# A change to a kernel

A Trainium2 kernel in Tile. Each change is traced through the code before it is run; then its result is given, and at the end why.

## The inputs

From the reference program:

~~~python
kernel_name = 'mk_conv_preact_d2_conv_nchw32_4fd965'
def setup_inputs(seed: int = 0):
    np.random.seed(seed)
    _w = jnp.asarray
    def _rec_inputs():
        import jax
        import jax.numpy as jnp
        _gk = jax.random.key(seed)
        x = -0.00033 + 1 * jax.random.normal(jax.random.fold_in(_gk, 1), (8, 32, 252, 252), jnp.float32)
        return x
    x = _rec_inputs()
    def _L0_conv_setup():
        import jax, jax.numpy as jnp
        import numpy as np
        key = jax.random.key(seed)
        k1, k2 = jax.random.split(key)
        x = jax.random.normal(k1, (8, 32, 252, 252), dtype=jnp.float32)
        weight = jax.random.normal(k2, (32, 32, 5, 5), dtype=jnp.float32)
        return {'x': x, 'weight': weight}
    _L0_conv_all = _L0_conv_setup()
    _L0_conv_in = {k: v for k, v in _L0_conv_all.items() if k in ('weight', )}
    del _L0_conv_all
    def _L1_conv_setup():
        import jax, jax.numpy as jnp
        import numpy as np
        key = jax.random.key(seed)
        k1, k2 = jax.random.split(key)
        x = jax.random.normal(k1, (8, 32, 252, 252), dtype=jnp.float32)
        weight = jax.random.normal(k2, (32, 32, 5, 5), dtype=jnp.float32)
        return {'x': x, 'weight': weight}
    _L1_conv_all = _L1_conv_setup()
    _L1_conv_in = {k: v for k, v in _L1_conv_all.items() if k in ('weight', )}
    del _L1_conv_all
    return {
        "x": x,
        "L0_conv_weight": _L0_conv_in["weight"],
        "L1_conv_weight": _L1_conv_in["weight"],
    }
~~~

## The kernel

This version passes the check below.

~~~python
from contextlib import ExitStack
import concourse.bass as bass
import concourse.tile as tile
from concourse import mybir
from concourse.masks import make_identity
from concourse._compat import with_exitstack
F32 = mybir.dt.float32
BF16 = mybir.dt.bfloat16
AF = mybir.ActivationFunctionType
ALU = mybir.AluOpType
AX = mybir.AxisListType
E = mybir.EngineType
P = 128
Q = 32
EPS = 1e-5
SLOT = 15.3
@with_exitstack
def tile_conv_preact_x2(ctx: ExitStack, tc: tile.TileContext, x: bass.AP, w0: bass.AP, w1: bass.AP, out: bass.AP):
    nc = tc.nc
    B, C, H, W = x.shape
    K = w0.shape[1]
    assert (C, K, H, W) == (32, 5, 252, 252)
    NB = H // 2
    NT = 4
    ROWS = 4 * NT
    NCH = 8
    WIN = (NB + 2, NB + 3)
    WOUT = (NB, NB + 1)
    WMAX = WIN[1]
    NPIX = NB * NB
    PIECE = 1134
    NPIECE = NPIX // PIECE
    NU = 6 * 3 * P
    const = ctx.enter_context(tc.tile_pool(name="const", bufs=1))
    xpool = ctx.enter_context(tc.tile_pool(name="xpool", bufs=2))
    spool = ctx.enter_context(tc.tile_pool(name="spool", bufs=2))
    ypool = ctx.enter_context(tc.tile_pool(name="ypool", bufs=9))
    tpool = ctx.enter_context(tc.tile_pool(name="tpool", bufs=5))
    vpool = ctx.enter_context(tc.tile_pool(name="vpool", bufs=1))
    cpool = ctx.enter_context(tc.tile_pool(name="cpool", bufs=2))
    wpool = ctx.enter_context(tc.tile_pool(name="wpool", bufs=3))
    opool = ctx.enter_context(tc.tile_pool(name="opool", bufs=2))
    small = ctx.enter_context(tc.tile_pool(name="small", bufs=2))
    dram = ctx.enter_context(tc.tile_pool(name="dram", bufs=1, space=bass.MemoryType.DRAM))
    psum = ctx.enter_context(tc.tile_pool(name="psum", bufs=4, space=bass.MemoryType.PSUM))
    V, A, G, T, S = nc.vector, nc.scalar, nc.gpsimd, nc.tensor, nc.sync
    stt = V.scalar_tensor_tensor
    table = []
    def at(t: float, fn, *args, **kw):
        table.append((t, len(table), fn, args, kw))
    def ps_tile(name: str):
        return psum.tile([P, 2, 512], F32, tag="ps", name=name)
    def quad(cp: int, rp: int) -> slice:
        q = 2 * cp + rp
        return slice(q * Q, (q + 1) * Q)
    quads = [(cp, rp) for cp in range(2) for rp in range(2)]
    halves = [slice(0, 64), slice(64, 128)]
    def runs(rows):
        got = []
        for i, r in enumerate(rows):
            if got and r == got[-1][1] + 2 * got[-1][2]:
                got[-1][2] += 1
            else:
                got.append([i, r, 1])
        return got
    def image_row(r: int) -> int:
        if r < 0:
            return -r if r == -1 else 0
        return {252: 250, 253: 249, 254: 2, 255: 3, 256: 3}.get(r, r)
    xs, xtail = {}, {}
    def load(b: int, c: int, lo: int, n: int):
        if lo == ROWS:
            xtail[b] = small.tile([P, 2, 256], F32, tag="xtail", name=f"xtail_{b}")
        elif lo == 0:
            xs[b, c] = xpool.tile([P, ROWS, 256], F32, tag="xs", name=f"xs_{b}_{c}")
        t = xtail[b] if lo == ROWS else xs[b, c][:, lo : lo + n]
        q0 = c * ROWS + lo
        for cp, rp in quads[: 2 if once(b, c) else 4]:
            rows = [image_row(2 * (q0 + i) - 3 + rp) for i in range(n)]
            for i, r, m in runs(rows):
                S.dma_start(t[quad(cp, rp), i : i + m, 1 - cp : 1 - cp + W], x[b, :, r : r + 2 * m - 1 : 2, :])
    def borders(b: int, c: int, lo: int, n: int):
        t = xtail[b] if lo == ROWS else xs[b, c][:, lo : lo + n]
        G.tensor_copy(t[0:64, :, 0:255:254], t[0:64, :, 2:251:248])
        if once(b, c):
            G.tensor_copy(t[0:64, :, 253:254], t[0:64, :, 251:252])
            G.tensor_copy(t[0:64, :, 255:256], t[0:64, :, 3:4])
        else:
            G.tensor_copy(t[64:128, :, 252:253], t[64:128, :, 250:251])
            G.tensor_copy(t[64:128, :, 254:255], t[64:128, :, 2:3])
    def even_columns(b: int, c: int, lo: int, n: int):
        t = xs[b, c][:, lo : lo + n]
        A.copy(t[64:128, :, 0:256:2], t[0:64, :, 1:256:2])
    def once(b: int, c: int) -> bool:
        return b == 0 and c < 3
    def parts(b: int, c: int):
        if b == 0 and c < 3:
            return (((0, ROWS),), ((0, 2), (2, 14)), ((0, 2), (2, 14)))[c]
        return ((0, ROWS),) + (((ROWS, 2),) if c == NCH - 1 else ())
    ident = const.tile([P, P], F32, tag="ident", name="ident")
    member = const.tile([P, C // 2], F32, tag="member", name="member")
    member2 = const.tile([P, C // 2], F32, tag="member2", name="member2")
    avg = {}
    coef = const.tile([P, 5], F32, tag="coef", name="coef")
    eye = const.tile([P, Q], F32, tag="eye", name="eye")
    resid = const.tile([P, 6, Q], F32, tag="resid", name="resid")
    def matrices():
        avg_yy = const.tile([P, 4, C // 2, 2], F32, tag="avg_yy", name="avg_yy")
        avg_sy = const.tile([P, 4, C // 2, 2], F32, tag="avg_sy", name="avg_sy")
        avg_ss = const.tile([P, C // 2, 8], F32, tag="avg_ss", name="avg_ss")
        V.tensor_reduce(member, ident.rearrange("p (g j) -> p g j", j=8), axis=AX.X, op=ALU.add)
        for q in range(4):
            for e in range(2):
                G.tensor_scalar(avg_sy[:, q, :, e], member, 1.0 / 8, None, ALU.mult)
        for j in range(8):
            G.tensor_scalar(avg_ss[:, :, j], member, 1.0 / 8, None, ALU.mult)
        V.tensor_reduce(member2, ident.rearrange("p (q g e) -> p g q e", q=4, e=2), axis=AX.XY, op=ALU.add)
        for q in range(4):
            for e in range(2):
                G.tensor_scalar(avg_yy[:, q, :, e], member2, 1.0 / 8, None, ALU.mult)
        avg["yy"] = avg_yy.rearrange("p q g e -> p (q g e)")
        avg["sy"] = avg_sy.rearrange("p q g e -> p (q g e)")
        avg["ss"] = avg_ss.rearrange("p g j -> p (g j)")
        for i, v in enumerate((1.0, -3.0, 3.0, 6.0, -1.0)):
            V.memset(coef[:, i : i + 1], v)
    GR = ((0.25, -1 / 6, -1 / 6, 1 / 24, 1 / 24, 0.0), (0.0, -1 / 6, 1 / 6, 1 / 12, -1 / 12, 0.0))
    def residual():
        V.tensor_reduce(eye, ident.rearrange("p (q o) -> p o q", o=Q), axis=AX.X, op=ALU.add)
        for cp, rp in quads:
            for k in range(6):
                G.tensor_scalar(resid[quad(cp, rp), k, :], eye[quad(cp, rp), :], GR[1 - rp][k], None, ALU.mult)
    stats, norm = {}, {}
    def begin_sums(b: int, l: int):
        n = (NPIECE, NCH)[l]
        stats[b, l] = (
            small.tile([P, 2, n], F32, tag=f"acc{l}", name=f"acc_{b}_{l}"),
            small.tile([P, 1], F32, tag=f"negk{l}", name=f"negk_{b}_{l}"),
        )
    def first_sum(b: int, l: int, i: int, n: int, src, junk, reduce: bool = False):
        if i == 0:
            begin_sums(b, l)
        acc, negk = stats[b, l]
        if reduce:
            V.tensor_reduce(acc[:, 0, i : i + 1], src, axis=AX.X, op=ALU.add)
        else:
            A.activation(junk, src, AF.Identity, accum_out=acc[:, 0, i : i + 1])
        if i == 0:
            V.tensor_scalar(negk, acc[:, 0, 0:1], -1.0 / n, None, ALU.mult)
    def second_sum(b: int, l: int, i: int, src, junk):
        acc, negk = stats[b, l]
        A.activation(junk, src, AF.Square, bias=negk, accum_out=acc[:, 1, i : i + 1])
    pieces = {}
    def load_piece(b: int, i: int):
        src = x[b].rearrange("ch h w -> (ch h w)").rearrange("(p n) -> p n", p=P)
        if b == 0:
            t = ypool.tile([P, PIECE], F32, tag="y", name=f"st_{b}_{i}")
        else:
            t = spool.tile([P, PIECE], F32, tag="st", name=f"st_{b}_{i}")
        S.dma_start(t, src[:, i * PIECE : (i + 1) * PIECE])
        pieces[b, i] = t
    def piece_sums(b: int, i: int, reduce: bool = False):
        t = pieces.pop((b, i))
        first_sum(b, 0, i, PIECE, t, t, reduce)
        second_sum(b, 0, i, t, t)
    SUMMED = (0, 3, 6, 8, 10, 12)
    OTHERS = tuple(i for i in range(NPIECE) if i not in SUMMED)
    bn = const.tile([P, 3 * len(OTHERS), 6], F32, tag="bn", name="bn")
    def first_sums(i: int):
        t = pieces[0, i]
        if i in SUMMED:
            j = SUMMED.index(i)
            junk = vpool.tile([P, PIECE], BF16, tag="junk", name=f"junk_0_{i}")
            first_sum(0, 0, j, PIECE, t, junk)
            second_sum(0, 0, j, t, junk)
        else:
            j, n = OTHERS.index(i), PIECE // 3
            for k in range(3):
                V.bn_stats(bn[:, 3 * j + k, :], t[:, k * n : (k + 1) * n])
    def summed_moments():
        n, f = len(SUMMED) * PIECE, len(SUMMED) / NPIECE
        acc, negk = stats[0, 0]
        tot = tiny("tot", 0, 0, 2)
        V.tensor_reduce(tot, acc[:, :, 0 : len(SUMMED)], axis=AX.X, op=ALU.add)
        mv = tiny("mva", 0, 0, 2)
        V.tensor_scalar(mv, tot, 1.0 / n, None, ALU.mult)
        dk = tiny("dk", 0, 0)
        V.tensor_add(dk, mv[:, 0:1], negk)
        nvar = tiny("nvara", 0, 0)
        stt(nvar, dk, dk, mv[:, 1:2], ALU.mult, ALU.subtract)
        V.tensor_scalar(nvar, nvar, f, None, ALU.mult)
        chain[0, 0] = [mv, nvar]
    def first_mean():
        f = len(OTHERS) / NPIECE
        mva, nvara = chain[0, 0]
        ba = tiny("ba", 0, 0, 2)
        V.bn_aggr(ba, bn)
        diff = tiny("diff", 0, 0)
        V.tensor_sub(diff, ba[:, 0:1], mva[:, 0:1])
        mv = tiny("mv", 0, 0, 2)
        stt(mv[:, 0:1], diff, f, mva[:, 0:1], ALU.mult, ALU.add)
        chain[0, 0] = [mv, nvara, diff, ba]
    def first_variance():
        f = len(OTHERS) / NPIECE
        mv, nvara, diff, ba, pm = chain[0, 0]
        sq = tiny("sq", 0, 0)
        stt(sq, diff, -f * (1 - f), diff, ALU.mult, ALU.mult)
        nvar = tiny("nvar", 0, 0)
        stt(nvar, ba[:, 1:2], -f, nvara, ALU.mult, ALU.add)
        V.tensor_add(nvar, nvar, sq)
        chain[0, 0] = [mv, nvar, pm]
    def root_table():
        t = tiny("std", 0, 0)
        A.activation(t, coef[:, 0:1], AF.Sqrt)
    def tiny(name: str, b: int, l: int, n: int = 1):
        return small.tile([P, n], F32, tag=name, name=f"{name}_{b}_{l}")
    chain = {}
    def moments(b: int, l: int):
        acc, negk = stats.pop((b, l))
        tot = tiny("tot", b, l, 2)
        V.tensor_reduce(tot, acc, axis=AX.X, op=ALU.add)
        mv = tiny("mv", b, l, 2)
        V.tensor_scalar(mv, tot, 1.0 / NPIX, None, ALU.mult)
        dk = tiny("dk", b, l)
        V.tensor_add(dk, mv[:, 0:1], negk)
        nvar = tiny("nvar", b, l)
        stt(nvar, dk, dk, mv[:, 1:2], ALU.mult, ALU.subtract)
        chain[b, l] = [mv, nvar]
    spare = []
    def group_mean(b: int, l: int):
        mv = chain[b, l][0]
        pm = spare[-1][:, 1, 509:511]
        T.matmul(pm[:, 0:1], avg[("ss", "yy")[l]], mv[:, 0:1], start=True, stop=True)
        if l == 0:
            T.matmul(pm[:, 1:2], avg["sy"], mv[:, 0:1], start=True, stop=True)
        chain[b, l].append(pm)
    def deviations(b: int, l: int):
        mv, nvar, pm = chain[b, l]
        n = 2 - l
        mean = tiny("mean", b, l, 2)
        V.tensor_copy(mean[:, 0:n], pm[:, 0:n])
        m = tiny(f"means{l}", b, l, 5)
        V.tensor_scalar(m, coef, mean[:, n - 1 : n], None, ALU.mult)
        dev = tiny("dev", b, l)
        V.tensor_sub(dev, mv[:, 0:1], mean[:, 0:1])
        sq = tiny("sq", b, l)
        stt(sq, dev, dev, nvar, ALU.mult, ALU.subtract)
        norm[b, l] = [None, m]
        chain[b, l] = [sq]
    def group_var(b: int, l: int):
        pv = spare[-1][:, 1, 511:512]
        T.matmul(pv, avg[("sy", "yy")[l]], chain[b, l][0], start=True, stop=True)
        chain[b, l] = [pv]
    def variance(b: int, l: int):
        var = tiny("var", b, l)
        V.tensor_scalar(var, chain[b, l][0], EPS, None, ALU.add)
        std = tiny("std", b, l)
        A.activation(std, var, AF.Sqrt)
        chain[b, l] = [var, std]
    def inverse(b: int, l: int):
        var, std = chain.pop((b, l))
        inv = tiny("inv", b, l)
        V.reciprocal(inv, std)
        fix = tiny("fix", b, l)
        V.tensor_mul(fix, inv, inv)
        V.tensor_mul(fix, fix, var)
        V.tensor_scalar(fix, fix, -0.5, 1.5, ALU.mult, ALU.add)
        rstd = tiny(f"rstd{l}", b, l)
        V.tensor_mul(rstd, inv, fix)
        norm[b, l][0] = rstd
    def finish_stats(b: int, l: int, *times):
        for t, fn in zip(times, (moments, group_mean, deviations, group_var, variance, inverse)):
            at(t, fn, b, l)
    udram, uraw, wraw, scaled = {}, {}, {}, {}
    def load_weights(l: int, eng):
        t = ypool.tile([P, K, K, C], F32, tag="y", name=f"wraw{l}")
        for q in range(4):
            eng.dma_start(t[q * Q : (q + 1) * Q], (w0, w1)[l])
        wraw[l] = t
    def fill_blocks(l: int, blocks, v):
        for cp, rp in quads:
            for cq, rq in quads:
                rr = [i for i in range(3) if 0 <= 2 * i - rp + rq < K]
                cc = [i for i in range(3) if 0 <= 2 * i - cp + cq < K]
                a, e = 2 * rr[0] - rp + rq, 2 * cc[0] - cp + cq
                n, m = len(rr), len(cc)
                to = (2 * cq + rq) * Q
                v.tensor_copy(
                    blocks[quad(cp, rp), rr[0] : rr[0] + n, cc[0] : cc[0] + m, to : to + Q],
                    wraw[l][quad(cp, rp), a : a + 2 * n - 1 : 2, e : e + 2 * m - 1 : 2, :],
                )
                yield
    def first_blocks():
        blocks = wraw["b"] = ypool.tile([P, 3, 3, P], F32, tag="y", name="blocks0")
        G.memset(blocks, 0.0)
        for _ in fill_blocks(0, blocks, G):
            pass
    def first_transform():
        blocks = wraw["b"]
        u = uraw[0] = wpool.tile([P, 6, 3, P], F32, tag="u", name="uraw0")
        g2, g1, g0 = (blocks[:, i] for i in range(3))
        A.activation(u[:, 0], g0, AF.Copy, scale=0.25)
        A.copy(u[:, 5], g2)
        t = vpool.tile([P, 2, 3, P], F32, tag="s", name="g_sums")
        V.tensor_add(t[:, 0], g0, g2)
        V.tensor_add(u[:, 1], t[:, 0], g1)
        V.tensor_sub(u[:, 2], g1, t[:, 0])
        stt(t[:, 1], g2, 4.0, g0, ALU.mult, ALU.add)
        stt(u[:, 3], g1, 2.0, t[:, 1], ALU.mult, ALU.add)
        stt(u[:, 4], g1, -2.0, t[:, 1], ALU.mult, ALU.add)
        for k, f in ((2, 1 / 6), (4, 1 / 24), (1, -1 / 6), (3, 1 / 24)):
            A.activation(u[:, k], u[:, k], AF.Copy, scale=f)
    def transform_weights(l: int, v):
        blocks = ypool.tile([P, 3, 3, P], F32, tag="y", name=f"blocks{l}")
        v.memset(blocks, 0.0)
        yield from fill_blocks(l, blocks, v)
        u = wpool.tile([P, 6, 3, P], F32, tag="u", name=f"uraw{l}")
        g2, g1, g0 = (blocks[:, i] for i in range(3))
        for fn, *args in (
            (v.tensor_scalar, u[:, 0], g0, 0.25, None, ALU.mult),
            (v.tensor_copy, u[:, 5], g2),
            (v.tensor_add, u[:, 3], g0, g2),
            (v.tensor_add, u[:, 1], u[:, 3], g1),
            (v.tensor_scalar, u[:, 1], u[:, 1], -1 / 6, None, ALU.mult),
            (v.tensor_sub, u[:, 2], g1, u[:, 3]),
            (v.tensor_scalar, u[:, 2], u[:, 2], 1 / 6, None, ALU.mult),
            (v.tensor_scalar, g2, g2, 4.0, None, ALU.mult),
            (v.tensor_add, g0, g0, g2),
            (v.tensor_scalar, g1, g1, 2.0, None, ALU.mult),
            (v.tensor_add, u[:, 3], g0, g1),
            (v.tensor_scalar, u[:, 3], u[:, 3], 1 / 24, None, ALU.mult),
            (v.tensor_sub, u[:, 4], g0, g1),
            (v.tensor_scalar, u[:, 4], u[:, 4], 1 / 24, None, ALU.mult),
        ):
            fn(*args)
            yield
        uraw[l] = u
        while True:
            yield
    def keep_weights(l: int):
        d = dram.tile([P, NU], F32, tag=f"ud{l}", name=f"ud{l}")
        A.dma_start(d, uraw[l].rearrange("p k c q -> p (k c q)"))
        udram[l] = d
    def fetch_weights(b: int, l: int):
        u = wpool.tile([P, 6, 3, P], F32, tag="u", name=f"u_{b}_{l}")
        S.dma_start(u.rearrange("p k c q -> p (k c q)"), udram[l])
        scaled[b, l] = u
    def add_residual(eng, u, ks):
        for cp, rp in quads:
            to = (2 * (1 - cp) + (1 - rp)) * Q
            dst = u[quad(cp, rp), ks, 1 + cp, to : to + Q]
            eng.tensor_add(dst, dst, resid[quad(cp, rp), ks])
    def scale_weights(b: int, l: int):
        flat = scaled[b, l].rearrange("p k c q -> p (k c q)")
        A.activation(flat, flat, AF.Copy, scale=norm[b, l][0])
    pairs = (slice(2, 5, 2), slice(1, 4, 2), slice(0, 6, 5))
    def scale_points(b: int, l: int, ks: slice):
        u, f = scaled[b, l], "p k c q -> p k (c q)"
        A.activation(u[:, ks].rearrange(f), u[:, ks].rearrange(f), AF.Copy, scale=norm[b, l][0])
    def first_weights(ks: slice):
        if (0, 0) not in scaled:
            scaled[0, 0] = wpool.tile([P, 6, 3, P], F32, tag="u", name="u_0_0")
        u, f = scaled[0, 0], "p k c q -> p k (c q)"
        dst, src = u[:, ks].rearrange(f), uraw[0][:, ks].rearrange(f)
        if ks.start == 2:
            V.tensor_scalar(dst, src, norm[0, 0][0], None, ALU.mult)
        else:
            A.activation(dst, src, AF.Copy, scale=norm[0, 0][0])
    ts = {}
    ytile, ytail = {}, {}
    def transform(t0: float, b: int, l: int, c: int, late: float = 0):
        wi = WIN[l]
        got = {}
        def differences():
            v = vpool.tile([P, ROWS, wi], F32, tag="v", name=f"v_{b}_{l}_{c}")
            u1 = vpool.tile([P, NT, wi], F32, tag="u1", name=f"u1_{b}_{l}_{c}")
            u2 = vpool.tile([P, NT, wi], F32, tag="u2", name=f"u2_{b}_{l}_{c}")
            if l == 0:
                t = xs.pop((b, c))[:, :, 0:256:2]
                nxt = (xs[b, c + 1] if c + 1 < NCH else xtail[b])[:, :, 0:256:2]
            else:
                t = ytile[b, c]
                nxt = ytile[b, c + 1] if c + 1 < NCH else ytail[b]
            V.tensor_sub(v[:, 0 : ROWS - 2], t[:, 2:ROWS], t[:, 0 : ROWS - 2])
            stt(u1, t[:, 1:ROWS:4], -4.0, t[:, 3:ROWS:4], ALU.mult, ALU.add)
            stt(u2[:, 0 : NT - 1], t[:, 2 : ROWS - 4 : 4], -4.0, t[:, 4:ROWS:4], ALU.mult, ALU.add)
            V.tensor_sub(v[:, ROWS - 2 : ROWS], nxt[:, 0:2], t[:, ROWS - 2 : ROWS])
            stt(u2[:, NT - 1], t[:, ROWS - 2], -4.0, nxt[:, 0], ALU.mult, ALU.add)
            got.update(v=v.rearrange("p (t i) w -> p t i w", i=4), u1=u1, u2=u2)
        def points24():
            t = tpool.tile([P, 2, NT, wi], F32, tag="t", name=f"t24_{b}_{l}_{c}")
            V.tensor_sub(t[:, 0], got["u2"], got["u1"])
            stt(t[:, 1], got["v"][:, :, 1], -2.0, got["v"][:, :, 2], ALU.mult, ALU.add)
            ts[b, l, c] = {0: t}
        def point3():
            t = tpool.tile([P, 2, NT, wi], F32, tag="t", name=f"t13_{b}_{l}_{c}")
            stt(t[:, 1], got["v"][:, :, 1], 2.0, got["v"][:, :, 2], ALU.mult, ALU.add)
            ts[b, l, c][1] = t
        def point1():
            stt(ts[b, l, c][1][:, 0], got["u2"], norm[b, l][1][:, 3:4], got["u1"], ALU.add, ALU.add)
        def points05():
            t = tpool.tile([P, NT, 2, wi], F32, tag="t", name=f"t05_{b}_{l}_{c}")
            stt(t, got["v"][:, :, 0:2], -4.0, got["v"][:, :, 2:4], ALU.mult, ALU.add)
            ts[b, l, c][2] = t
        for dt, fn in ((0, differences), (3.6, points24), (4.9, point3), (5.5 + late, point1), (6.2, points05)):
            at(t0 + dt, fn)
    def conv(t0: float, b: int, l: int, c: int, nth: int):
        wo = WOUT[l]
        n = NT * wo
        got = {}
        def product(k: int):
            which, e = {2: (0, 0), 4: (0, 1), 1: (1, 0), 3: (1, 1), 0: (2, 0), 5: (2, 1)}[k]
            if e == 0:
                got[which] = ps_tile(f"m{which}_{b}_{l}_{c}")
                if which == 0:
                    spare[:] = [got[which]]
            ps, u, t = got[which], scaled[b, l], ts[b, l, c][which]
            rhs = t[:, :, e] if which == 2 else t[:, e]
            dst = ps[:, e, 0:n].rearrange("p (t w) -> p t w", t=NT)
            for i in range(3):
                T.matmul(dst, u[:, k, 2 - i, :], rhs[:, :, i : i + wo], start=(i == 0), stop=(i == 2))
        def rows(a):
            return a.rearrange("p (t w) -> p t w", t=NT)
        def yrow(i: int):
            cols = slice(1, 1 + wo) if l == 0 else slice(0, wo)
            return got["y"][:, i:ROWS:4, cols]
        def evacuate(e: int):
            if e == 0:
                got["d"] = cpool.tile([P, 2, n], F32, tag="d", name=f"d_{b}_{l}_{c}")
            m = norm[b, l][1]
            A.activation(got["d"][:, e], got[0][:, e, 0:n], AF.Identity, bias=m[:, (1, 0)[e] : (2, 1)[e]])
        def sums():
            got["s"] = vpool.tile([P, 2, n], F32, tag="s", name=f"s_{b}_{l}_{c}")
            V.tensor_add(got["s"], got[1][:, :, 0:n], got["d"])
        def differences():
            V.tensor_sub(got["d"], got[1][:, :, 0:n], got["d"])
        def middle():
            s, d = got["s"], got["d"]
            got["y"] = ypool.tile([P, ROWS, (WMAX, wo)[l]], F32, tag="y", name=f"y_{b}_{l}_{c}")
            if l == 0:
                ytile[b, c] = got["y"]
            stt(yrow(1), rows(d[:, 1]), 2.0, rows(d[:, 0]), ALU.mult, ALU.add)
            stt(yrow(2), rows(s[:, 1]), 4.0, rows(s[:, 0]), ALU.mult, ALU.add)
            V.tensor_add(s[:, 0], s[:, 0], s[:, 1])
            stt(d[:, 0], d[:, 1], 8.0, d[:, 0], ALU.mult, ALU.add)
        def outer(e: int):
            src, i = ("s", "d")[e], 3 * e
            stt(yrow(i), rows(got[2][:, e, 0:n]), norm[b, l][1][:, 2 + e : 3 + e], rows(got[src][:, 0]), ALU.add, ALU.add)
        for i, k in enumerate((2, 4, 1, 3, 0, 5)):
            at(t0 + 2.55 * i, product, k)
        at(t0 + 3.5, evacuate, 0)
        at(t0 + 6.2, evacuate, 1)
        at(t0 + 10.2, sums)
        at(t0 + 11.4, differences)
        at(t0 + 12.6, middle)
        at(t0 + SLOT - (2 if (b, l, c) == order[-1] else 0), outer, 0)
        at(t0 + SLOT, outer, 1)
        (keep if l == 0 else store)(t0 + SLOT + 1.5, b, c, got)
    def keep(t0: float, b: int, c: int, got):
        lo, hi = (1 if c == 0 else 0), (ROWS - 1 if c == NCH - 1 else ROWS)
        def stat(which: int):
            src = got["y"][:, lo:hi, 1 : 1 + NB]
            if which == 0:
                got["junk"] = vpool.tile([P, ROWS, NB], BF16, tag="junk", name=f"junk_{b}_{c}")
                first_sum(b, 1, c, (hi - lo) * NB, src, got["junk"][:, lo:hi])
            else:
                second_sum(b, 1, c, src, got["junk"][:, lo:hi])
        def reflect():
            y, copy = got["y"], A.copy
            copy(y[:, :, 0:1], y[:, :, 1:2])
            copy(y[0:64, :, NB + 1 : NB + 2], y[0:64, :, NB : NB + 1])
            copy(y[64:128, :, NB + 1 : NB + 2], y[64:128, :, NB - 1 : NB])
            copy(y[:, :, NB + 2 : NB + 3], y[:, :, 2:3])
            if c == 0:
                copy(y[:, 0, :], y[:, 1, :])
                t = ytail[b] = small.tile([P, 2, WMAX], F32, tag="ytail", name=f"ytail_{b}")
                copy(t, y[:, 2:4, :])
            if c == NCH - 1:
                for cp in range(2):
                    copy(y[quad(cp, 0), ROWS - 1, :], y[quad(cp, 0), ROWS - 2, :])
                    copy(y[quad(cp, 1), ROWS - 1, :], y[quad(cp, 1), ROWS - 3, :])
        at(t0, stat, 0)
        at(t0 + 2.7, stat, 1)
        at(t0 + 5.5, reflect)
    def store_last(t0: float, got):
        def interleave(i: int, n: int, engines):
            for h in range(2):
                if i == 0:
                    got["o", h] = opool.tile([P, 4, 2 * WOUT[1]], F32, tag="o", name=f"o_last_{h}")
                for s in range(2):
                    r = 8 * h + 4 * s + i
                    for cp in range(2):
                        dst, src = got["o", h][halves[s], i : i + n, cp::2], got["y"][halves[cp], r : r + n, :]
                        eng = engines[(4 * h + 2 * s + cp) % len(engines)]
                        (eng.copy if eng is A else eng.tensor_copy)(dst, src)
        def send(i: int, n: int):
            for h in range(2):
                for s in range(2):
                    for rp in range(2):
                        r = 2 * ((NCH - 1) * ROWS + 8 * h + 4 * s + i) - 1 + rp
                        m = min(n, (H + 1 - r) // 2)
                        if m > 0:
                            q = 2 * s + rp
                            S.dma_start(
                                out[B - 1, :, r : r + 2 * m - 1 : 2, :],
                                got["o", h][q * Q : (q + 1) * Q, i : i + m, 1 : 1 + W],
                            )
        at(t0 - 2.8, interleave, 0, 3, (A,))
        at(t0 - 2.6, send, 0, 3)
        at(t0, interleave, 3, 1, (A, V))
        at(t0 + 1, send, 3, 1)
    def store(t0: float, b: int, c: int, got):
        def interleave(h: int):
            o = got["o", h] = opool.tile([P, 4, 2 * WOUT[1]], F32, tag="o", name=f"o_{b}_{c}_{h}")
            for s in range(2):
                for cp in range(2):
                    A.copy(o[halves[s], :, cp::2], got["y"][halves[cp], 8 * h + 4 * s : 8 * h + 4 * s + 4, :])
        def send(h: int):
            o = got.pop(("o", h))
            for s in range(2):
                for rp in range(2):
                    r = 2 * (c * ROWS + 8 * h + 4 * s) - 1 + rp
                    use = [i for i in range(4) if 0 <= r + 2 * i < H]
                    if not use:
                        continue
                    i, m = use[0], len(use)
                    q = 2 * s + rp
                    S.dma_start(
                        out[b, :, r + 2 * i : r + 2 * i + 2 * m - 1 : 2, :], o[q * Q : (q + 1) * Q, i : i + m, 1 : 1 + W]
                    )
        if (b, c) == (B - 1, NCH - 1):
            store_last(t0, got)
            return
        at(t0, interleave, 0)
        at(t0 + 2.7, send, 0)
        at(t0 + 5.0, interleave, 1)
        at(t0 + 7.7, send, 1)
    order = [(0, 0, c) for c in range(NCH)]
    for k in range((B - 1) * NCH):
        order += [(1 + k // NCH, 0, k % NCH), (k // NCH, 1, k % NCH)]
    order += [(B - 1, 1, c) for c in range(NCH)]
    for n in ((0, 1, 0), (B - 2, 1, NCH - 2)):
        i = order.index(n)
        order[i : i + 2] = order[i + 1], n
    inputs = [(b, c) for b in range(B) for c in range(NCH)]
    t0 = -100.0
    at(t0, load_weights, 0, A)
    at(t0, make_identity, nc, ident)
    at(t0 + 0.1, matrices)
    at(t0 + 0.2, root_table)
    for i in range(3):
        at(t0, load_piece, 0, i)
    for n, part in (((0, 0), (0, ROWS)), ((0, 1), (0, 2))):
        at(t0, load, *n, *part)
        at(t0 + 12, borders, *n, *part)
        at(t0 + 12.5, even_columns, *n, *part)
    for i in range(3, 7):
        at(t0, load_piece, 0, i)
    at(t0 + 4, first_blocks)
    for i in range(NPIECE):
        at(t0 + 5 + 1.7 * i, first_sums, i)
        if i + 7 < NPIECE:
            at(t0 + 5.1 + 1.7 * i, load_piece, 0, i + 7)
    at(t0 + 14.5, first_transform)
    at(t0 + 14, residual)
    transform(t0 + 13, *order[0], late=50)
    for n, part in (((0, 1), (2, 14)), ((0, 2), (0, 2)), ((0, 2), (2, 14))):
        at(t0 + 26, load, *n, *part)
        at(t0 + 35, borders, *n, *part)
        at(4.2 if n[1] == 2 and part[0] else t0 + 69, even_columns, *n, *part)
    at(t0 + 27, load_weights, 1, S)
    at(t0 + 29, lambda: spare.append(ps_tile("ps_first")))
    def warm():
        for _ in range(3):
            T.matmul(spare[-1][:, 0, 0:WARM], ident, ts[order[0]][0][:, 0, 0, 0:WARM], start=True, stop=True)
    WARM = 128
    at(t0 + 28.5, summed_moments)
    at(t0 + 30, first_mean)
    at(t0 + 31, group_mean, 0, 0)
    at(t0 + 31.5, first_variance)
    at(t0 + 32, deviations, 0, 0)
    at(t0 + 33, group_var, 0, 0)
    at(t0 + 34, variance, 0, 0)
    at(t0 + 35, inverse, 0, 0)
    for i, ks in enumerate((slice(2, 3), slice(4, 5), pairs[1], pairs[2])):
        at(t0 + 66 + i, first_weights, ks)
        at(t0 + 66.5 + i, lambda ks=ks: add_residual(V, scaled[0, 0], ks))
    at(1.0, keep_weights, 0)
    steps = transform_weights(1, G)
    for i in range(32):
        at(8.0 + i // 5 * SLOT, next, steps)
    at(8 * SLOT, keep_weights, 1)
    for i, (b, l, c) in enumerate(order):
        t0 = i * SLOT
        conv(t0, b, l, c, i)
        if i + 1 < len(order):
            transform(t0 + 1.6, *order[i + 1])
            nb, nl, ncx = order[i + 1]
            k = inputs.index((nb, ncx)) + 2
            if nl == 0 and 2 < k < len(inputs):
                for part in parts(*inputs[k]):
                    at(t0 + 4.0, load, *inputs[k], *part)
                    at(t0 + 15.5, borders, *inputs[k], *part)
        if l == 0 and b + 1 < B:
            wide = 1 if b == 0 else 2
            if c == 0:
                at(t0 + 1.0, load_piece, b + 1, 0)
                at(t0 + 1.0, load_piece, b + 1, 1)
            if c < NPIECE // 2:
                for j in range(2):
                    p = 2 * c + j
                    t = t0 + (j * SLOT if wide == 2 else 2.7 * j) + 9.0
                    at(t, piece_sums, b + 1, p)
                    if p + 2 < NPIECE:
                        at(t + 2.6, load_piece, b + 1, p + 2)
            if c == 2:
                at(t0 + 14, fetch_weights, b + 1, 0)
            if c == NCH - 1:
                finish_stats(b + 1, 0, *(t0 + t for t in (1.55, 5.05, 5.15, 7.6, 7.65, 7.7)))
                for j, ks in enumerate(pairs):
                    at(t0 + (10.5, 11.5, 16.9)[j], scale_points, b + 1, 0, ks)
                    at(t0 + (11.3, 16.9, 20)[j], lambda b=b, ks=ks: add_residual(G, scaled[b + 1, 0], ks))
        if l == 0 and c == NCH - 1:
            t0 += SLOT
            at(t0 + 0.3, fetch_weights, b, 1)
            finish_stats(b, 1, *(t0 + t for t in (9.9, 12.7, SLOT + 1.55, SLOT + 5.05, SLOT + 5.15, SLOT + 6.45)))
            for j, ks in enumerate(pairs):
                at(t0 + SLOT + (8.8, 8.9, 12.5)[j], scale_points, b, 1, ks)
                at(t0 + SLOT + (9.8, 11.5, 13.5)[j], lambda b=b, ks=ks: add_residual(G, scaled[b, 1], ks))
    with tc.manual_schedule(engines={E.PE, E.DVE, E.Activation, E.Pool, E.SP}):
        for _, _, fn, args, kw in sorted(table, key=lambda e: e[:2]):
            fn(*args, **kw)
_OUTS = [((8, 32, 252, 252), "float32")]
def kernel(**inputs):
    import numpy as _np
    import concourse.bacc as _bacc
    import concourse.tile as _tile
    from concourse import mybir as _mybir
    from concourse.bass_utils import run_bass_kernel_spmd as _run
    laid = {
        "x": _np.ascontiguousarray(inputs["x"]),
        "L0_conv_weight": _np.ascontiguousarray(_np.transpose(inputs["L0_conv_weight"], (1, 2, 3, 0))),
        "L1_conv_weight": _np.ascontiguousarray(_np.transpose(inputs["L1_conv_weight"], (1, 2, 3, 0))),
    }
    nc = _bacc.Bacc("TRN2", target_bir_lowering=False, num_devices=1)
    arrays, args = {}, []
    for name, a in laid.items():
        arrays[f"in_{name}_dram"] = a
        args.append(nc.dram_tensor(f"in_{name}_dram", a.shape, _mybir.dt.from_np(a.dtype), kind="ExternalInput").ap())
    for i, (shape, dtype) in enumerate(_OUTS):
        dt = _mybir.dt.from_np(_np.dtype(dtype))
        args.append(nc.dram_tensor(f"out_{i}_dram", shape, dt, kind="ExternalOutput").ap())
    with _tile.TileContext(nc) as tc:
        tile_conv_preact_x2(tc, *args)
    r = _run(nc, [arrays], core_ids=[0])
    got = tuple(r.results[0][f"out_{i}_dram"] for i in range(len(_OUTS)))
    return got[0]
~~~

## The check

Each version is built for the chip and then run in the instruction-level simulator with its race detector on. The run must end, and the outputs must be finite and agree with the reference within bounds. A version can fail by a data race, a semaphore race, a deadlock, NaN or inf, wrong values, a read of memory that it has not written, or a refusal by the build. The simulator fills memory that was never written with NaN and refuses most reads of bytes that still belong to an earlier tile. Tile gives a tile its slot at its first write; tiles of one tag take their slots in the order in which the code first writes them, while other ready work may be reordered; a deadlock over slots is found when the kernel is built. The race detector takes semaphore waits and drains, with what follows from them, as order. Queue order serves between TensorE's matmuls and transposes, except in the row-tile case below; on another engine it does not order a compute instruction's write after an earlier compute instruction's read, whatever the distance. It also counts as data races, when nothing orders them, two engines on one PSUM bank and 32-partition quadrant, reads included; two matmuls from different row tiles of one tiling mode into one bank and quadrant; and two Pool instructions in which different Q7 cores both read or both write the same 16 partitions, the cores being counted from each operand's start partition. A wait on an engine's compute instruction covers its earlier compute instructions. Most reads of SBUF or PSUM bytes last written under another tensor's name are refused, padding included.

## Change 1, to the kernel above

~~~diff
--- before.py
+++ after.py
@@ -95,7 +95,7 @@
         return b == 0 and c < 3
     def parts(b: int, c: int):
         if b == 0 and c < 3:
-            return (((0, ROWS),), ((0, 2), (2, 14)), ((0, 2), (2, 14)))[c]
+            return (((0, 10), (10, 6)), ((0, 2), (2, 14)), ((0, 2), (2, 14)))[c]
         return ((0, ROWS),) + (((ROWS, 2),) if c == NCH - 1 else ())
     ident = const.tile([P, P], F32, tag="ident", name="ident")
     member = const.tile([P, C // 2], F32, tag="member", name="member")
@@ -125,10 +125,13 @@
             V.memset(coef[:, i : i + 1], v)
     GR = ((0.25, -1 / 6, -1 / 6, 1 / 24, 1 / 24, 0.0), (0.0, -1 / 6, 1 / 6, 1 / 12, -1 / 12, 0.0))
     def residual():
-        V.tensor_reduce(eye, ident.rearrange("p (q o) -> p o q", o=Q), axis=AX.X, op=ALU.add)
+        gr = const.tile([P, 6], F32, tag="gr", name="gr")
         for cp, rp in quads:
             for k in range(6):
-                G.tensor_scalar(resid[quad(cp, rp), k, :], eye[quad(cp, rp), :], GR[1 - rp][k], None, ALU.mult)
+                G.memset(gr[quad(cp, rp), k : k + 1], GR[1 - rp][k])
+        V.tensor_reduce(eye, ident.rearrange("p (q o) -> p o q", o=Q), axis=AX.X, op=ALU.add)
+        for k in range(6):
+            V.tensor_scalar(resid[:, k, :], eye, gr[:, k : k + 1], None, ALU.mult)
     stats, norm = {}, {}
     def begin_sums(b: int, l: int):
         n = (NPIECE, NCH)[l]
@@ -165,6 +168,7 @@
     SUMMED = (0, 3, 6, 8, 10, 12)
     OTHERS = tuple(i for i in range(NPIECE) if i not in SUMMED)
     bn = const.tile([P, 3 * len(OTHERS), 6], F32, tag="bn", name="bn")
+    bn_sums = const.tile([P, 6], F32, tag="bn_sums", name="bn_sums")
     def first_sums(i: int):
         t = pieces[0, i]
         if i in SUMMED:
@@ -181,20 +185,20 @@
         acc, negk = stats[0, 0]
         tot = tiny("tot", 0, 0, 2)
         V.tensor_reduce(tot, acc[:, :, 0 : len(SUMMED)], axis=AX.X, op=ALU.add)
-        mv = tiny("mva", 0, 0, 2)
+        mv = bn_sums[:, 0:2]
         V.tensor_scalar(mv, tot, 1.0 / n, None, ALU.mult)
         dk = tiny("dk", 0, 0)
         V.tensor_add(dk, mv[:, 0:1], negk)
-        nvar = tiny("nvara", 0, 0)
+        nvar = bn_sums[:, 2:3]
         stt(nvar, dk, dk, mv[:, 1:2], ALU.mult, ALU.subtract)
         V.tensor_scalar(nvar, nvar, f, None, ALU.mult)
         chain[0, 0] = [mv, nvar]
     def first_mean():
         f = len(OTHERS) / NPIECE
         mva, nvara = chain[0, 0]
-        ba = tiny("ba", 0, 0, 2)
+        ba = bn_sums[:, 3:5]
         V.bn_aggr(ba, bn)
-        diff = tiny("diff", 0, 0)
+        diff = bn_sums[:, 5:6]
         V.tensor_sub(diff, ba[:, 0:1], mva[:, 0:1])
         mv = tiny("mv", 0, 0, 2)
         stt(mv[:, 0:1], diff, f, mva[:, 0:1], ALU.mult, ALU.add)
@@ -361,63 +365,81 @@
             scaled[0, 0] = wpool.tile([P, 6, 3, P], F32, tag="u", name="u_0_0")
         u, f = scaled[0, 0], "p k c q -> p k (c q)"
         dst, src = u[:, ks].rearrange(f), uraw[0][:, ks].rearrange(f)
-        if ks.start == 2:
-            V.tensor_scalar(dst, src, norm[0, 0][0], None, ALU.mult)
-        else:
-            A.activation(dst, src, AF.Copy, scale=norm[0, 0][0])
+        A.activation(dst, src, AF.Copy, scale=norm[0, 0][0])
     ts = {}
     ytile, ytail = {}, {}
-    def transform(t0: float, b: int, l: int, c: int, late: float = 0):
+    def transform(t0: float, b: int, l: int, c: int):
         wi = WIN[l]
         got = {}
-        def differences():
-            v = vpool.tile([P, ROWS, wi], F32, tag="v", name=f"v_{b}_{l}_{c}")
-            u1 = vpool.tile([P, NT, wi], F32, tag="u1", name=f"u1_{b}_{l}_{c}")
-            u2 = vpool.tile([P, NT, wi], F32, tag="u2", name=f"u2_{b}_{l}_{c}")
+        def source():
             if l == 0:
-                t = xs.pop((b, c))[:, :, 0:256:2]
-                nxt = (xs[b, c + 1] if c + 1 < NCH else xtail[b])[:, :, 0:256:2]
-            else:
-                t = ytile[b, c]
-                nxt = ytile[b, c + 1] if c + 1 < NCH else ytail[b]
-            V.tensor_sub(v[:, 0 : ROWS - 2], t[:, 2:ROWS], t[:, 0 : ROWS - 2])
-            stt(u1, t[:, 1:ROWS:4], -4.0, t[:, 3:ROWS:4], ALU.mult, ALU.add)
-            stt(u2[:, 0 : NT - 1], t[:, 2 : ROWS - 4 : 4], -4.0, t[:, 4:ROWS:4], ALU.mult, ALU.add)
-            V.tensor_sub(v[:, ROWS - 2 : ROWS], nxt[:, 0:2], t[:, ROWS - 2 : ROWS])
-            stt(u2[:, NT - 1], t[:, ROWS - 2], -4.0, nxt[:, 0], ALU.mult, ALU.add)
-            got.update(v=v.rearrange("p (t i) w -> p t i w", i=4), u1=u1, u2=u2)
-        def points24():
-            t = tpool.tile([P, 2, NT, wi], F32, tag="t", name=f"t24_{b}_{l}_{c}")
-            V.tensor_sub(t[:, 0], got["u2"], got["u1"])
-            stt(t[:, 1], got["v"][:, :, 1], -2.0, got["v"][:, :, 2], ALU.mult, ALU.add)
-            ts[b, l, c] = {0: t}
+                nxt = xs[b, c + 1] if c + 1 < NCH else xtail[b]
+                return xs[b, c][:, :, 0:256:2], nxt[:, :, 0:256:2]
+            return ytile[b, c], ytile[b, c + 1] if c + 1 < NCH else ytail[b]
+        def row_pairs(j0: int = 0, j1: int = NT):
+            if j0 == 0:
+                got["v"] = vpool.tile([P, ROWS, wi], F32, tag="v", name=f"v_{b}_{l}_{c}")
+            v, (t, nxt) = got["v"], source()
+            r0, r1 = 4 * j0, min(4 * j1, ROWS - 2)
+            V.tensor_sub(v[:, r0:r1], t[:, r0 + 2 : r1 + 2], t[:, r0:r1])
+            if j1 == NT:
+                V.tensor_sub(v[:, r1:ROWS], nxt[:, 0:2], t[:, r1:ROWS])
+            got["vt"] = v.rearrange("p (t i) w -> p t i w", i=4)
+        def row_quads(j0: int = 0, j1: int = NT):
+            if j0 == 0:
+                got["u1"] = vpool.tile([P, NT, wi], F32, tag="u1", name=f"u1_{b}_{l}_{c}")
+                got["u2"] = vpool.tile([P, NT, wi], F32, tag="u2", name=f"u2_{b}_{l}_{c}")
+            u1, u2, (t, nxt) = got["u1"], got["u2"], source()
+            r0, k1 = 4 * j0, min(j1, NT - 1)
+            stt(u1[:, j0:j1], t[:, r0 + 1 : 4 * j1 : 4], -4.0, t[:, r0 + 3 : 4 * j1 : 4], ALU.mult, ALU.add)
+            stt(u2[:, j0:k1], t[:, r0 + 2 : 4 * k1 : 4], -4.0, t[:, r0 + 4 : 4 * k1 + 1 : 4], ALU.mult, ALU.add)
+            if j1 == NT:
+                stt(u2[:, k1], t[:, ROWS - 2], -4.0, nxt[:, 0], ALU.mult, ALU.add)
+        def point2(j0: int = 0, j1: int = NT):
+            if j0 == 0:
+                t = tpool.tile([P, 2, NT, wi], F32, tag="t", name=f"t24_{b}_{l}_{c}")
+                ts[b, l, c] = {0: t}
+            V.tensor_sub(ts[b, l, c][0][:, 0, j0:j1], got["u2"][:, j0:j1], got["u1"][:, j0:j1])
+        def point4(j0: int = 0, j1: int = NT):
+            vt = got["vt"][:, j0:j1]
+            stt(ts[b, l, c][0][:, 1, j0:j1], vt[:, :, 1], -2.0, vt[:, :, 2], ALU.mult, ALU.add)
         def point3():
-            t = tpool.tile([P, 2, NT, wi], F32, tag="t", name=f"t13_{b}_{l}_{c}")
-            stt(t[:, 1], got["v"][:, :, 1], 2.0, got["v"][:, :, 2], ALU.mult, ALU.add)
-            ts[b, l, c][1] = t
+            if (b, l, c) != order[0]:
+                ts[b, l, c][1] = tpool.tile([P, 2, NT, wi], F32, tag="t", name=f"t13_{b}_{l}_{c}")
+            stt(ts[b, l, c][1][:, 1], got["vt"][:, :, 1], 2.0, got["vt"][:, :, 2], ALU.mult, ALU.add)
         def point1():
+            if (b, l, c) == order[0]:
+                ts[b, l, c][1] = tpool.tile([P, 2, NT, wi], F32, tag="t", name=f"t13_{b}_{l}_{c}")
             stt(ts[b, l, c][1][:, 0], got["u2"], norm[b, l][1][:, 3:4], got["u1"], ALU.add, ALU.add)
         def points05():
             t = tpool.tile([P, NT, 2, wi], F32, tag="t", name=f"t05_{b}_{l}_{c}")
-            stt(t, got["v"][:, :, 0:2], -4.0, got["v"][:, :, 2:4], ALU.mult, ALU.add)
+            stt(t, got["vt"][:, :, 0:2], -4.0, got["vt"][:, :, 2:4], ALU.mult, ALU.add)
             ts[b, l, c][2] = t
-        for dt, fn in ((0, differences), (3.6, points24), (4.9, point3), (5.5 + late, point1), (6.2, points05)):
-            at(t0 + dt, fn)
+        if (b, l, c) == order[0]:
+            for j in (0, 2):
+                for fn in (row_quads, point2, row_pairs, point4):
+                    at(t0 + j / 10, fn, j, j + 2)
+            at(t0 + 4.9, point1)
+            at(t0 + 5.5, point3)
+        else:
+            for dt, fn in ((0, row_pairs), (2, row_quads), (3.6, point2), (4.2, point4), (4.9, point3), (5.5, point1)):
+                at(t0 + dt, fn)
+        at(t0 + 6.2, points05)
     def conv(t0: float, b: int, l: int, c: int, nth: int):
         wo = WOUT[l]
         n = NT * wo
         got = {}
-        def product(k: int):
+        def product(k: int, j0: int = 0, j1: int = NT):
             which, e = {2: (0, 0), 4: (0, 1), 1: (1, 0), 3: (1, 1), 0: (2, 0), 5: (2, 1)}[k]
-            if e == 0:
+            if e == 0 and j0 == 0:
                 got[which] = ps_tile(f"m{which}_{b}_{l}_{c}")
                 if which == 0:
                     spare[:] = [got[which]]
             ps, u, t = got[which], scaled[b, l], ts[b, l, c][which]
             rhs = t[:, :, e] if which == 2 else t[:, e]
-            dst = ps[:, e, 0:n].rearrange("p (t w) -> p t w", t=NT)
+            dst = ps[:, e, 0:n].rearrange("p (t w) -> p t w", t=NT)[:, j0:j1]
             for i in range(3):
-                T.matmul(dst, u[:, k, 2 - i, :], rhs[:, :, i : i + wo], start=(i == 0), stop=(i == 2))
+                T.matmul(dst, u[:, k, 2 - i, :], rhs[:, j0:j1, i : i + wo], start=(i == 0), stop=(i == 2))
         def rows(a):
             return a.rearrange("p (t w) -> p t w", t=NT)
         def yrow(i: int):
@@ -446,7 +468,11 @@
             src, i = ("s", "d")[e], 3 * e
             stt(yrow(i), rows(got[2][:, e, 0:n]), norm[b, l][1][:, 2 + e : 3 + e], rows(got[src][:, 0]), ALU.add, ALU.add)
         for i, k in enumerate((2, 4, 1, 3, 0, 5)):
-            at(t0 + 2.55 * i, product, k)
+            if (b, l, c) == order[0] and i < 2:
+                for j in (0, 2):
+                    at(t0 + 1.3 * i + 2.55 * j / 2, product, k, j, j + 2)
+            else:
+                at(t0 + 2.55 * i, product, k)
         at(t0 + 3.5, evacuate, 0)
         at(t0 + 6.2, evacuate, 1)
         at(t0 + 10.2, sums)
@@ -547,43 +573,41 @@
     at(t0, make_identity, nc, ident)
     at(t0 + 0.1, matrices)
     at(t0 + 0.2, root_table)
-    for i in range(3):
-        at(t0, load_piece, 0, i)
-    for n, part in (((0, 0), (0, ROWS)), ((0, 1), (0, 2))):
-        at(t0, load, *n, *part)
-        at(t0 + 12, borders, *n, *part)
-        at(t0 + 12.5, even_columns, *n, *part)
-    for i in range(3, 7):
+    for i in range(7):
         at(t0, load_piece, 0, i)
     at(t0 + 4, first_blocks)
     for i in range(NPIECE):
-        at(t0 + 5 + 1.7 * i, first_sums, i)
+        at(t0 + 5 + 1.5 * i, first_sums, i)
         if i + 7 < NPIECE:
-            at(t0 + 5.1 + 1.7 * i, load_piece, 0, i + 7)
-    at(t0 + 14.5, first_transform)
-    at(t0 + 14, residual)
-    transform(t0 + 13, *order[0], late=50)
-    for n, part in (((0, 1), (2, 14)), ((0, 2), (0, 2)), ((0, 2), (2, 14))):
-        at(t0 + 26, load, *n, *part)
-        at(t0 + 35, borders, *n, *part)
-        at(4.2 if n[1] == 2 and part[0] else t0 + 69, even_columns, *n, *part)
-    at(t0 + 27, load_weights, 1, S)
-    at(t0 + 29, lambda: spare.append(ps_tile("ps_first")))
-    def warm():
-        for _ in range(3):
-            T.matmul(spare[-1][:, 0, 0:WARM], ident, ts[order[0]][0][:, 0, 0, 0:WARM], start=True, stop=True)
-    WARM = 128
+            at(t0 + 5.1 + 1.5 * i, load_piece, 0, i + 7)
+    at(t0 + 14, first_transform)
+    at(t0 + 18, residual)
+    head = [(inputs[i], part) for i in range(3) for part in parts(*inputs[i])]
+    for i, (n, part) in enumerate(head):
+        at(t0 + 26 + i / 10, load, *n, *part)
+        at(t0 + (29.5, 32, 32, 36, 37, 75)[i], borders, *n, *part)
+        at(t0 + (30.2, 62, 62.1, 66, 66.1, 100 + 4.2)[i], even_columns, *n, *part)
+        if i == 3:
+            at(t0 + 26 + i / 10, load_weights, 1, S)
+    def warm(n: int, src):
+        for _ in range(n):
+            T.matmul(spare[-1][:, 0, 0:P], ident, src[:, 0:P], start=True, stop=True)
+    at(t0 + 26, lambda: spare.append(ps_tile("ps_first")))
+    at(t0 + 26, lambda: warm(9, pieces[0, 12]))
     at(t0 + 28.5, summed_moments)
-    at(t0 + 30, first_mean)
-    at(t0 + 31, group_mean, 0, 0)
-    at(t0 + 31.5, first_variance)
-    at(t0 + 32, deviations, 0, 0)
-    at(t0 + 33, group_var, 0, 0)
-    at(t0 + 34, variance, 0, 0)
-    at(t0 + 35, inverse, 0, 0)
+    at(t0 + 29, first_mean)
+    at(t0 + 29.5, group_mean, 0, 0)
+    at(t0 + 30, first_variance)
+    at(t0 + 30, warm, 2, ident)
+    at(t0 + 30.5, deviations, 0, 0)
+    at(t0 + 31.5, group_var, 0, 0)
+    at(t0 + 32, warm, 8, ident)
+    at(t0 + 32.5, variance, 0, 0)
+    at(t0 + 33.5, inverse, 0, 0)
+    transform(t0 + 64, *order[0])
     for i, ks in enumerate((slice(2, 3), slice(4, 5), pairs[1], pairs[2])):
-        at(t0 + 66 + i, first_weights, ks)
-        at(t0 + 66.5 + i, lambda ks=ks: add_residual(V, scaled[0, 0], ks))
+        at(t0 + (60, 60.1, 65, 65.1)[i], first_weights, ks)
+        at(t0 + 66.5 + i, lambda ks=ks: add_residual(G, scaled[0, 0], ks))
     at(1.0, keep_weights, 0)
     steps = transform_weights(1, G)
     for i in range(32):
~~~

### Trace

1. Hunks in order.
 - `parts`: chunk (0,0) splits into rows 0-9 and 10-15 (tag `xs`).
 - `residual`: new const `gr`; `resid` is now written by V instead of G.
 - `bn_sums`: a const of 6 columns replaces small tags `mva`, `nvara`, `ba`, `diff`.
 - `first_weights`: all on A.
 - `transform`: split into `row_pairs`, `row_quads`, `point2`, `point4`, with halves for `order[0]`; `xs.pop` is gone.
 - `product`: row halves for k=2 and k=4 of the first conv (PSUM banks of `m0`).
 - Head schedule: new times, `warm` matmuls into `ps_first`, first transform at t0+64, `add_residual` for u_0_0 on G.

2. `parts` and `load`. `head` has six entries: (0,0)(0,10), (0,0)(10,6), (0,1)(0,2), (0,1)(2,14), (0,2)(0,2), (0,2)(2,14), which matches the six-long time tuples. `lo == 10` is neither 0 nor ROWS, so it slices the existing `xs_0_0`. Loads cover columns 1-252 of partitions 0-63; `borders` fills 0, 254, 253 and 255; `even_columns` fills the upper half's even columns, the only ones the transform reads. Each part runs load, borders, even in time order: 26/29.5/30.2, 26.1/32/62, 26.2/32/62.1, 26.3/36/66, 26.4/37/66.1, 26.5/75/104.2. No byte is read before it is written.

3. Slots of tag `xs`, bufs=2. `xs_0_0` and `xs_0_1` take both. `xs_0_2` is first written at t0+26.4, yet `xs_0_0` is read by V at t0+64 and t0+64.2. Does this close a cycle? The S queue stops at entry 4 until `xs_0_0` is released. Behind it stand entry 5 and the loads of the main phase; `load_weights(1)` at 26.3 is ahead of it. G stops at `borders` of entry 4 (t0+37), with entries 0-3 (29.5, 32, 32, 36) ahead. A stops at `even_columns` of entry 4 (66.1), with 62, 62.1, 65, 65.1 and 66 ahead; entry 3's even copy at 66 needs only entries before 4.
 V up to t0+64.2 needs rows of `xs_0_0` (even copies at 30.2 and 62) and rows 0-1 of `xs_0_1` (62.1). Its other operands are the fresh `v`, `u1`, `u2` and t24. None needs S past entry 4, G past t0+37 or A past 66. V therefore reaches the last read, the slot is released, and S, G and A go on. The slot is given at the first write of `xs_0_2`, and only once `xs_0_0` is released, so no live data is overwritten. No cycle.

4. `xs` in the main phase. In slot t0, `row_pairs` runs at +1.6 and `row_quads` at +3.6; the load that reuses the slot is at +4.0, after both. Keeping dict entries adds no access, and the keys are unique.

5. Transform arithmetic. Halves (0,2): `v[0:8] = t[2:10] - t[0:8]`, rows up to 9, inside the first part. `u1[0:2]` uses rows 1,5 and 3,7; `u2[0:2]` uses 2,6 and 4,8. Halves (2,4): r1=14, `v[8:14]` from 10-15 and 8-13, then `v[14:16]` from `nxt`; `u1[2:4]` from 9,13 and 11,15; k1=3, `u2[2:3]` from 10 and 12; `u2[:, 3]` from row 14 and `nxt[0]`. Full calls: `t[2:12:4]` = 2,6,10 against `t[4:13:4]` = 4,8,12. All agree with the old slices. For `order[0]`, `point1` allocates t13 and runs before `point3`; elsewhere `point3` comes first and allocates. `norm[0,0][1]` exists since `deviations` at 30.5.

6. First conv halves. Order on T: k2 rows 0-1 (0), k4 rows 0-1 (1.3), k2 rows 2-3 (2.55), k4 rows 2-3 (3.85). k=2 writes bank 0 of `m0`, k=4 bank 1. Does the second `start=True` in bank 0 damage the first half? The Trainium skill's PSUM page says `first_mm` clears written bits over the bank but leaves the data; the first half's three matmuls are finished in issue order and nothing accumulates there again. Columns are 0-251 and 252-503, disjoint. `evacuate(0)` at 3.5 follows both halves of k=2 and reads bank 0 alone; k4's second half is in bank 1, and `evacuate(1)` at 6.2 follows it.

7. `warm`. `ps_first` is created at t0+26 before its first use. Nine matmuls read `pieces[0, 12]`, which only `piece_sums` would pop, and that runs for b >= 1. `wraw1` takes a `y` slot at 26.3, after this reader in code; the accessor is counted in the release. Warm writes bank 0, while `pm` (509-510) and `pv` (511) are in bank 1, so V's reads at 30.5 and 32.5 meet no warm write in their bank. Warm matmuls overwrite one another only on TensorE, in one tile position. `ident` is finite, and `pieces[0, 12]` is loaded data that `first_sums` leaves alone (`junk` is separate).

8. Statistics. `bn_sums` columns: 0-1 mean and second moment, 2 variance, 3-4 from `bn_aggr`, 5 `diff`; each is written by V before its read, with Tile's dependency on the same tensor. Order: 28.5, 29, 29.5 (`pm` appended as fifth), 30 unpacks five entries, 30.5 three. The lists fit. Space falls: eight small slots go, two tiny consts arrive.

9. `residual`. 24 memsets write every quadrant of `gr` with `GR[1 - rp][k]`; then V multiplies `eye` by `gr[:, k:k+1]`, a [P,1] scalar starting at partition 0 like `eye`. The values equal the former ones. No two memsets write the same partitions and column, and each quadrant is always addressed from its own start, so the core split is constant.

10. `first_weights` and `add_residual`. All four key slices (2; 4; 1,3; 0,5) are disjoint, scaled on A at 60, 60.1, 65, 65.1 after `inverse` at 33.5. G adds at 66.5-69.5, in SBUF only, on quadrant slices whose operands share a start partition; `resid` is now only read by G, always by the same cores. `product` of k=2 at 0 comes after them. The G queue reaches them after the release of step 3.

11. Piece loads. Tag `y` holds wraw0, st 0-6 and blocks0, nine in all; `st_7` at 5.1 follows `first_blocks` (4) and `first_sums(0)` (5); each later load follows one more `first_sums`, up to `st_13` at 14.1. No shortage.

12. Weighing: no fault was found. The riskiest access is the first write of `xs_0_2` ahead, in code order, of the reads of `xs_0_0`; it closes because V's `row_pairs(2, 4)` at t0+64.2 depends on nothing queued behind that load. The residual doubt is the builder's treatment of that inversion. Forecast: a pass.

Verdict before the run: it passes the check (chance of passing: 83 in 100).

### Result

The version passed the check.

## Why change 1 passed

A near version read memory that it had not written, or went out of bounds:

~~~text
RuntimeError: Attempt to read data for sbuf tensor xs_0_0_282 (id: 45) accessed memory that's partially uninitialized
~~~

From that version to this one:

~~~diff
--- before.py
+++ after.py
@@ -587,5 +587,5 @@
         at(t0 + 26 + i / 10, load, *n, *part)
         at(t0 + (29.5, 32, 32, 36, 37, 75)[i], borders, *n, *part)
-        at(t0 + (30.2, 68.5, 68.6, 71.5, 71.6, 100 + 4.2)[i], even_columns, *n, *part)
+        at(t0 + (30.2, 62, 62.1, 66, 66.1, 100 + 4.2)[i], even_columns, *n, *part)
         if i == 3:
             at(t0 + 26 + i / 10, load_weights, 1, S)
@@ -607,6 +607,6 @@
     transform(t0 + 64, *order[0])
     for i, ks in enumerate((slice(2, 3), slice(4, 5), pairs[1], pairs[2])):
-        at(t0 + (68, 68.1, 70, 70.5)[i], first_weights, ks)
-        at(t0 + 70.5 + i, lambda ks=ks: add_residual(G, scaled[0, 0], ks))
+        at(t0 + (60, 60.1, 65, 65.1)[i], first_weights, ks)
+        at(t0 + 66.5 + i, lambda ks=ks: add_residual(G, scaled[0, 0], ks))
     at(1.0, keep_weights, 0)
     steps = transform_weights(1, G)
~~~

The code fixes the issue order: `sorted(table, key=lambda e: e[:2])` calls the functions by time, so a read sorted before its write sees memory not yet filled.

For the first three chunks, partitions 64-127 of `xs` get the even columns only from `A.copy(t[64:128, :, 0:256:2], t[0:64, :, 1:256:2])`. The first transform starts at `t0 + 64`. Its first halves read rows 0-9 of `xs_0_0`, filled by the copy at 30.2. Its second halves, at 64.2, read rows up to 15, and `row_pairs` and `row_quads` also take rows from `nxt`, that is `xs_0_1` rows 0-1.

Here those copies stand at 62 and 62.1, ahead of 64.2. In the near version they stood at 68.5 and 68.6, so `row_quads(2, 4)` at 64.2, whose first operands are rows 9, 13 and 11, 15, came first. Rows 11, 13 and 15 of the upper half were unwritten. The message names `xs_0_0` and "partially uninitialized", which fits; the exact instruction is likely, since the message does not name it. `xs_0_1` was exposed in the same way by 68.6.

`xs_0_2` is written on S at 26.4 in the slot `xs_0_0` must leave; V's reads at 64.2 need nothing behind that load, so there is no cycle.

On a chip. No chip run of this version is shown, and a pass in the simulator leaves that open.

The trace in hindsight. The forecast was right. Step 3 decided it: it names the even copies at 30.2, 62 and 62.1 as what V needs up to 64.2, the comparison the near version failed. Step 2 listed the copy times, and its "No byte is read before it is written" rested on that later comparison. Step 12 named the slot inversion as the riskiest access rather than the copy times; both close. The pass settles its doubt about the builder's handling of that inversion in the simulator.

To carry over. When a timed schedule moves the first transform or the copies that fill its input, compare each copy's time with the earliest read of every row it fills, the next chunk's first two rows included.
